# A change to a kernel

A Trainium2 kernel in raw Bass. Each change is traced through the code before it is run; then its result is given, and at the end why.

## The inputs

From the reference program:

~~~python
kernel_name = 'mk_adaln_d1_jaxref_r8_6d5e88'
~~~

The reference program's inputs, by name, type and shape:

~~~text
L0_attn_x: float32 [32, 256, 128]
L0_attn_Wq1: float32 [128, 128]
L0_attn_bq1: float32 [128]
L0_attn_Wk1: float32 [128, 128]
L0_attn_bk1: float32 [128]
L0_attn_Wk2: float32 [128, 128]
L0_attn_bk2: float32 [128]
L0_attn_Wproj: float32 [128, 128]
L0_attn_bproj: float32 [128]
L0_ffn_centroids: float32 [8, 128]
L0_ffn_ln_g: float32 [8, 128]
L0_ffn_ln_b: float32 [8, 128]
L0_ffn_W1: float32 [8, 128, 512]
L0_ffn_b1: float32 [8, 512]
L0_ffn_W2: float32 [8, 512, 128]
L0_ffn_b2: float32 [8, 128]
L0_c: float32 [32, 128]
L0_wmod: float32 [128, 768]
~~~

## The kernel

This version passes the check below. Parts that the changes do not touch are left out, as marked.

~~~python
import math
from contextlib import ExitStack
import numpy as np
import concourse.bass as bass
from concourse import mybir
P = 128
F32 = mybir.dt.float32
BF16 = mybir.dt.bfloat16
I32 = mybir.dt.int32
ALU = mybir.AluOpType
ACT = mybir.ActivationFunctionType
AX = mybir.AxisListType
LN_EPS = 1e-5
CUM_EPS = 1e-6
MA_SLOPE = 0.02
MA_K = 0.02
LN_SCALE = 2.0 ** -44
LN_SHIFT = -44 * 0.6931471805599453
def build_block(nc, x, Wq1, bq1, Wk1, bk1, Wk2, bk2, Wproj, bproj, centroids, ln_g, ln_b,
                W1, b1, W2, b2, cond, wmod, out):
    B, L, D = x.shape
    E, _, F = W1.shape
    T = B * L
    NT = T // P
    CS = 2
    CT = CS * L
    CN = CT // P
    NC = T // CT
    GT = 2 * CN
    NG = NT // GT
    FT = 2 * P
    FS = FT // P
    NJ = T // FT + E - 1
    FC = F // P
    RS = T + FT
    W = D + 1
    RW = W + 2 * D
    NV = 2 + FC
    XR = 8
    RR = 8
    UR = 12
    FR = 9
    IR = 16
    WR = 3
# ... lines 45 to 47 left out
    ISQ = float(D) ** -0.5
    KAPPA = MA_SLOPE * ISQ
    STEPS = NC + 6
# ... lines 51 to 53 left out
    rows_dram = nc.dram_tensor("expert_rows", (E * RS + FT, RW), F32, kind="Internal").ap()
    gates_dram = nc.dram_tensor("gates_rows", (2, B, D), F32, kind="Internal").ap()
    shift_dram = nc.dram_tensor("shift_rows", (3, B, D), BF16, kind="Internal").ap()
    with ExitStack() as ctx:
        def sb(name, shape, dt=F32):
            return ctx.enter_context(nc.sbuf_tensor(name, shape, dt))
        def sem(name):
            return ctx.enter_context(nc.semaphore(name))
# ... lines 62 to 64 left out
        bank = [ctx.enter_context(nc.psum_tensor(f"bank{i}", [P, 512], F32)) for i in range(8)]
        ps_t, ps_q, ps_k, ps_k2, ps_proj, ps_h, ps_gate, ps_rank = bank
        ident = sb("ident", [P, P])
        lower = sb("lower", [P, P], BF16)
# ... lines 69 to 88 left out
        w_raw = early[:, 0:4 * P].rearrange("p (n d) -> p n d", n=4)
        wT = sb("wT", [P, 4, P])
        bias_raw = sb("bias_raw", [P, 3])
        bias = sb("bias", [P, 3])
        cent_raw = sb("cent_raw", [E, D])
        centT = sb("centT", [P, E])
        cond_sb = sb("cond_sb", [B, D])
        cond_th = sb("cond_th", [B, D])
        cond_silu = sb("cond_silu", [B, D])
        condT = sb("condT", [P, B])
        wmod_sb = early[:, 4 * P:4 * P + 6 * D]
        mod = sb("mod", [P, 4, B])
        gate_raw = sb("gate_raw", [B, 2, D])
        gate_sign = sb("gate_sign", [B, 2, D])
        gate_abs = sb("gate_abs", [B, 2, D])
        gates = sb("gates", [B, 2, D])
        bproj_bc = sb("bproj_bc", [B, D])
        shift_f = sb("shift_f", [B, 3, D])
        shift_bf = sb("shift_bf", [B, 3, D], BF16)
        shift_in = sb("shift_in", [3, B, D], BF16)
        wg = sb("wg", [P, B, D])
        w2_all = sb("w2_all", [P, E, F])
        b2_bc = sb("b2_bc", [P, E, D])
        lnbias = sb("lnbias", [P, 1])
        epsv = sb("epsv", [P, 1])
# ... lines 114 to 120 left out
        def carve(shape):
            a, n = used[0], int(np.prod(shape))
            used[0] += n
            assert used[0] <= 12 * CT
            names = " ".join("abcd"[:len(shape)])
            return shared[:, a:a + n].rearrange(f"p ({names}) -> p {names}", **dict(zip("abcd", shape)))
# ... lines 127 to 129 left out
        SR = carve([CS, L])
# ... lines 131 to 186 left out
        IN_X = XR * CN * D // (FS * RW)
        full_x = x_flat[:, 0:IN_X * FS * RW].rearrange("p (k s w) -> p k s w", k=IN_X, s=FS)
        full_own = sb("full", [P, FR - IN_X, FS, RW])
        def full(m):
            k = m % FR
            return full_x[:, k, :, :] if k < IN_X else full_own[:, k - IN_X, :, :]
        w1_sb = early[:, :].rearrange("p (k f) -> p k f", k=WR)
        bbn = sb("bbn", [P, 4, FS, 6])
        bmv = sb("bmv", [P, 4, FS, 2])
        blnv = sb("blnv", [P, 4, FS])
        brstd = sb("brstd", [P, 4, FS])
        ids = sb("ids", [P, IR, FS], I32)
        s_x = [sem(f"x_in{i}") for i in range(XR)]
        s_w = sem("weights_in"); s_small = sem("small_in"); s_cent_in = sem("centroids_in")
        s_cond = sem("cond_in"); s_mod_in = sem("mod_in"); s_params = sem("params_in")
        s_experts = sem("experts_in"); s_b2 = sem("b2_in")
        s_gout = sem("gates_out"); s_shout = sem("shift_out"); s_ga = sem("ga_in"); s_shift = sem("shift_in")
        s_pad_out = sem("pads_out")
        s_ident = sem("ident_ready"); s_const = sem("constants"); s_iota = sem("iota_ready")
        s_pads = sem("pad_rows_ready"); s_dconst = sem("dve_constants")
        s_th = sem("cond_tanh"); s_silu = sem("cond_silu"); s_condp = sem("condT_psum"); s_condT = sem("condT_ready")
        s_modp = sem("mod_psum"); s_mod = sem("mod_ready"); s_gatep = sem("gates_psum"); s_gate = sem("gate_steps")
        s_wTp = sem("wT_psum"); s_wT = sem("wT_ready"); s_bias = sem("bias_ready")
        s_centp = sem("centT_psum"); s_cent = sem("centT_ready")
        s_wg = sem("wg_ready")
        s_bnx = sem("x_bn"); s_agx = sem("x_aggr"); s_vx = sem("x_var_eps"); s_rx = sem("x_rstd"); s_negm = sem("neg_mean")
        s_bnz = sem("z_bn"); s_agz = sem("z_aggr")
        s_lnv = sem("ln_var"); s_rstd = sem("rstd_ready")
        s_xh = sem("xh_ready"); s_xT = sem("xT_psum"); s_hT = sem("hT_ready")
# ... lines 216 to 228 left out
        s_scat = [sem(f"rows_scattered{i}") for i in range(RR)]
        s_total = sem("totals_psum"); s_plan = sem("plan_steps"); s_planned = sem("plan_ready")
        s_first = sem("first_counts_read"); s_done = sem("first_tiles_of_expert")
        s_parp = sem("params_psum"); s_par = sem("params_ready")
# ... lines 233 to 240 left out
        def wait(eng, s, value):
            if value > 0:
                eng.wait_ge(s, value)
        def in_a(c):
            return 0 <= c < NC
        def in_b(j):
            return 0 <= j < NJ
        def scattered(eng, c):
            wait(eng, s_scat[c % RR], 16 * CN * (c // RR))
        def expert_of(eng, j):
            return eng.value_load(plan[0:1, j, 0:1], min_val=0, max_val=E - 1)
        def of_expert(table, e, lo, hi):
            return table[:, bass.ds(e, 1), lo:hi].rearrange("p o d -> p (o d)")
        block = ctx.enter_context(nc.Block())
        @block.sync
        def _(sp):
            def load_x(c):
                sp.dma_start(x_in[:, c % XR, :, :], xt[:, c * CN:(c + 1) * CN, :]).then_inc(s_x[c % XR], 16)
            def seqs_of(which, lo, n):
                return (gates_dram[which, lo:lo + n, :].rearrange("s d -> (s d)").partition_broadcast(P)
                        .rearrange("p (s d) -> p s d", s=n))
            load_x(0)
            load_x(1)
            for n, w in enumerate((Wk1, Wq1, Wk2, Wproj)):
                sp.dma_start(w_raw[:, n, :], w).then_inc(s_w, 16)
            for c in range(2, 4):
                load_x(c)
            for n, v in enumerate((bk1, bq1, bk2)):
                sp.dma_start(bias_raw[:, n:n + 1], v.rearrange("(p o) -> p o", o=1)).then_inc(s_small, 16)
            sp.dma_start(bproj_bc[:, :], bproj.partition_broadcast(B)).then_inc(s_small, 16)
            for c in range(4, 6):
                load_x(c)
            sp.wait_ge(s_gate, 5)
            sp.dma_start(gates_dram.rearrange("g b d -> b g d"), gates[:, :, :]).then_inc(s_gout, 16)
            sp.wait_ge(s_gout, 16)
            sp.dma_start(wg[:, 0:4, :], seqs_of(0, 0, 4)).then_inc(s_ga, 16)
            sp.wait_ge(s_gate, 10)
            sp.dma_start(shift_dram.rearrange("g b d -> b g d"), shift_bf[:, :, :]).then_inc(s_shout, 16)
            sp.wait_ge(s_shout, 16)
            sp.dma_start(shift_in[:, :, :], shift_dram).then_inc(s_shift, 16)
            for c in range(6, 8):
                load_x(c)
            for s in range(4, B, 4):
                sp.wait_ge(s_ga, 16 * (s // 4))
                sp.dma_start(wg[:, s:s + 4, :], seqs_of(0, s, 4)).then_inc(s_ga, 16)
            weights = [(w2_all[:, :, f * D:(f + 1) * D], W2[:, f * P:(f + 1) * P, :].rearrange("e p d -> p e d"))
                       for f in range(FC)]
            def fill(c):
                scattered(sp, c)
                for t in range(L // P):
                    sp.dma_start(rows[:, c % RR, :, W + D:RW].rearrange("p (s t) d -> p s t d", s=CS)[:, :, t, :],
                                 seqs_of(1, c * CS, CS)).then_inc(s_fill[c % RR], 16)
            for c in range(NC + 1):
# ... lines 294 to 309 left out
                if 8 <= c <= 8 + E // 2:
                    for e in range(2 * (c - 8), min(2 * (c - 8) + 2, E + 1)):
                        sp.dma_start(rows_dram[e * RS:e * RS + FT, :].rearrange("(s p) w -> p s w", p=P),
                                     pad_rows[:, :, :]).then_inc(s_pad_out, 16)
            sp.wait_ge(s_gatep, 1)
            sp.wait_ge(s_pad_out, 16 * (E + 1))
            for k in range(RR):
# ... lines 317 to 340 left out
        def _(pool):
# ... lines 342 to 350 left out
            pool.affine_select(out=lower[:, :], in_=lower[:, :], compare_op=ALU.is_gt, fill=0.0,
                               base=0, pattern=[[1, P]], channel_multiplier=-1).then_inc(s_const, 1)
            pool.affine_select(out=upper[:, :], in_=upper[:, :], compare_op=ALU.is_ge, fill=0.0,
                               base=0, pattern=[[-1, P]], channel_multiplier=1).then_inc(s_const, 1)
            pool.iota(base_i[:, :, :], pattern=[[0, NT], [RS, E]], base=FT, channel_multiplier=0).then_inc(s_iota, 1)
# ... lines 356 to 360 left out
            def first_rstd(a):
                pool.wait_ge(s_agx, CN * (a + 1))
                pool.tensor_scalar(veps[:, a, :], mv[:, a, 0, :, 1], LN_EPS, None, ALU.add).then_inc(s_vx, 1)
                pool.wait_ge(s_vx, a + 1)
                pool.tensor_tensor(rstd[:, a, 0, :], veps[:, a, :], neg_half[:, :], ALU.pow).then_inc(s_rx, 1)
                pool.wait_ge(s_rx, a + 1)
            def normalise_x(a):
                if a >= 4:
                    pool.wait_ge(s_rstd, a - 3)
                pool.wait_ge(s_negm, a + 1)
                wait(pool, s_xT, a - 1)
                for t in range(CN):
                    pool.tensor_scalar(xh[:, a % 2, t, :], x_in[:, a % XR, t, :], negm[:, a, 0, t:t + 1],
                                       rstd[:, a, 0, t:t + 1], ALU.add, ALU.mult).then_inc(s_xh, 1)
            def normalise_z(y):
                pool.wait_ge(s_rstd, y + 3)
                pool.wait_ge(s_negm, y + 7)
                wait(pool, s_zT, y - 1)
                for t in range(CN):
                    pool.tensor_scalar(zz[:, y % 2, t, :], rows[:, y % RR, t, W:W + D], negm[:, y + 6, 1, t:t + 1],
                                       rstd[:, y + 6, 1, t:t + 1], ALU.add, ALU.mult).then_inc(s_zz, 1)
            def gate_weights(c):
                if c % 2 == 0:
                    pool.wait_ge(s_ga, 16 * (c // 2 + 1))
                if c == 0:
                    pool.wait_ge(s_wT, 2)
                pool.tensor_tensor(wg[:, CS * c:CS * c + CS, :], wg[:, CS * c:CS * c + CS, :],
                                   wT[:, 3:4, :].to_broadcast([P, CS, D]), ALU.mult).then_inc(s_wg, 1)
            def number_rows(c):
                scattered(pool, c)
                pool.tensor_copy(rows[:, c % RR, :, D:W].bitcast(I32),
                                 token_no[:, c * CN:(c + 1) * CN].unsqueeze(2)).then_inc(s_tok, 1)
            def scatter(c, tiles):
                if tiles[0] == 0:
                    pool.wait_ge(s_tok, c + 1)
                    pool.wait_ge(s_row, c + 1)
                    pool.wait_ge(s_fill[c % RR], 32 * (c // RR + 1))
                    pool.wait_ge(s_slot, c // 2 + 1)
                for t in tiles:
                    pool.indirect_dma_start(rows_dram, bass.IndirectOffsetOnAxis(
                        ap=slots[:, c * CN + t:c * CN + t + 1], axis=0),
                        rows[:, c % RR, t, :], None).then_inc(s_scat[c % RR], 16)
            for c in range(-3, NC - 1):
                a, y, s = c + 3, c - 2, c - 5
                if in_a(c - 2):
                    number_rows(c - 2)
                if in_a(a):
                    if a < 4:
                        first_rstd(a)
                    normalise_x(a)
                for m in {-1: (0, 1), 0: (2,), 1: (3, 4)}.get(c, (c + 3,) if c > 1 else ()):
                    if in_a(m):
                        gate_weights(m)
                if in_a(s) and c < NC - 3:
                    scatter(s, range(0, 2))
                if c == NC - 3:
                    scatter(s, range(0, CN))
                if c == NC - 2:
                    scatter(s, range(2, CN))
                if in_a(y):
                    normalise_z(y)
                if in_a(s) and c < NC - 3:
                    scatter(s, range(2, CN))
# ... lines 424 to 449 left out
            def take_ids(u):
                pool.wait_ge(s_full[u % FR], 16 * (u // FR + 1))
                if u == 0:
                    pool.wait_ge(s_dconst, 11)
                if u == N1:
                    pool.wait_ge(s_planned, 3)
                wait(pool, s_uout[(u - IR) % UR], 16 * FS * ((u - IR) // UR + 1))
                pool.tensor_tensor(ids[:, u % IR, :], full(u)[:, :, D:W].bitcast(I32)
                                   .rearrange("p s w -> p (s w)"), twice_i[:, u, :], ALU.add).then_inc(b_ids, 1)
            def store(u):
                k = u % UR
                pool.wait_ge(b_ids, u + 1)
                pool.wait_ge(b_u, u + 1)
                for t in range(FS):
                    pool.indirect_dma_start(out_rows, bass.IndirectOffsetOnAxis(ap=ids[:, u % IR, t:t + 1], axis=0),
                                            u_sb[:, k, t, :], None, bounds_check=T - 1,
                                            oob_is_err=False).then_inc(s_uout[k], 16)
# ... lines 467 to 482 left out
        def _(pe):
# ... lines 484 to 496 left out
            def gate_products():
                for n, part in enumerate((2, 5)):
                    mm = pe.matmul(ps_gate[0:B, n * D:(n + 1) * D], condT[:, :], wmod_sb[:, part * D:(part + 1) * D],
                                   start=True, stop=True)
                mm.then_inc(s_gatep, 1)
            def tables():
                pe.wait_ge(s_cent_in, 16)
                pe.transpose(ps_h[:, 0:E], cent_raw[:, :], ident[0:E, 0:E]).then_inc(s_centp, 1)
                pe.wait_ge(s_iota, 5)
                pe.wait_ge(s_const, 6)
                pe.matmul(ps_rank[:, :], ones_bf[0:1, :], base_bf[:, :, :].rearrange("p t e -> p (t e)"),
                          start=True, stop=True, skip_group_check=True)
# ... lines 509 to 522 left out
            def transposed(dst, src):
                for t in range(CN):
                    mm = pe.transpose(dst[:, t * P:(t + 1) * P], src(t), ident[:, :])
                return mm
            def turn_z(z):
                pe.wait_ge(s_zz, CN * (z + 1))
                if z < NC - 3:
                    wait(pe, s_hT, 2 * (z + 6) if z + 6 < NC else 2 * NC)
                else:
                    pe.wait_ge(s_Sc, NC)
                    pe.wait_ge(s_h2T, 2 * z)
                transposed(ps_t if z < NC - 3 else ps_k, lambda t: zz[:, z % 2, t, :]).then_inc(s_zT, 1)
            def logits(z):
                pe.wait_ge(s_h2T, 2 * (z + 1))
                if z == 0:
                    pe.wait_ge(s_cent, 1)
                    pe.wait_ge(s_gate, 1)
                wait(pe, s_rt, 4 * (z // 2))
                if z == 7:
                    pe.wait_ge(s_par, 1)
                for t in range(CN):
                    at = ((z % 2) * CN + t) * E
                    mm = pe.matmul(ps_gate[:, at:at + E], h2T[:, z % 2, t * P:(t + 1) * P], centT[:, :],
                                   start=True, stop=True)
                mm.then_inc(s_lg, 1)
                if z == 6:
                    pe.wait_ge(s_params, 48)
                    for n in range(NV):
                        mm = pe.transpose(ps_gate[:, GT * E + n * E:GT * E + (n + 1) * E],
                                          params[:, n * D:(n + 1) * D], ident[0:E, 0:E])
                    mm.then_inc(s_parp, 1)
            def turn_back(z):
                wait(pe, s_row, z)
                transposed(ps_h, lambda t: h2T[:, z % 2, t * P:(t + 1) * P]).then_inc(s_h2, 1)
            def keys(n):
                pe.wait_ge(s_hT, 2 * (n + 1))
                wait(pe, s_Sc, n)
                if n == 0:
                    pe.wait_ge(s_wT, 2)
                pe.matmul(ps_k[:, :], wT[:, 0, :], hT[:, n % 3, :, :].rearrange("p s l -> p (s l)"),
                          start=True, stop=True).then_inc(s_kp, 1)
            def queries(q):
                wait(pe, s_S2, q)
                pe.matmul(ps_k2[:, :], wT[:, 2, :], hT[:, q % 3, :, :].rearrange("p s l -> p (s l)"),
                          start=True, stop=True).then_inc(s_k2p, 1)
                wait(pe, s_M, q)
                pe.matmul(ps_q[:, :], wT[:, 1, :], hT[:, q % 3, :, :].rearrange("p s l -> p (s l)"),
                          start=True, stop=True).then_inc(s_qp, 1)
            for c in range(-3, NC):
# ... lines 572 to 574 left out
                if in_a(c):
                    wait(pe, s_x1, c)
                    if c == 0:
                        pe.wait_ge(s_mod, 4)
                        pe.wait_ge(s_shift, 16)
                    pe.matmul(ps_proj[:, :], ident[:, :], x_in[:, c % XR, :, :].rearrange("p t d -> p (t d)"),
                              start=True, stop=False)
                    pe.matmul(ps_proj[:, :].rearrange("p (s t d) -> p s t d", s=CS, t=L // P), ones_bf[0:3, :],
                              shift_in[:, CS * c:CS * c + CS, :].unsqueeze(2).to_broadcast([3, CS, L // P, D]),
                              start=False, stop=False)
                    pe.wait_ge(s_Oar, c + 1)
# ... lines 586 to 608 left out
                if in_a(a):
                    wait(pe, s_hT, 2 * a)
                    wait(pe, s_h2T, 2 * max(0, z + 1))
                    for t in range(CN):
                        if a == 0 or t == 0:
# ... lines 614 to 623 left out
            def hidden(j):
                pe.wait_ge(b_zT, j + 1)
                pe.wait_ge(s_w1[j % WR], 16 * (j // WR + 1))
                wait(pe, b_hidA, j)
                for f in range(FC):
                    if j == 0 and f == 2:
                        pe.wait_ge(s_x1, NC)
                    pe.matmul((ps_k2, ps_proj)[f // 2][:, (f % 2) * FT:(f % 2 + 1) * FT],
                              w1_sb[:, j % WR, f * P:(f + 1) * P], zT[:, j % 2, :], start=True, stop=True
                              ).then_inc(b_l1, 1)
            def turn_tile(n):
                pe.wait_ge(b_z, FS * (n + 1))
                wait(pe, b_zT, n)
                pe.wait_ge(s_h2T, 2 * (NC - 3))
                for t in range(FS):
                    mm = pe.transpose(ps_t[:, t * P:(t + 1) * P], bz[:, n % 2, t, :], ident[:, :])
                mm.then_inc(b_zTp, 1)
            def expert_out(o):
                e = expert_of(pe, o)
                k = o % 2
                wait(pe, b_bias, o - 1)
                pe.wait_ge(b_hidA, o + 1)
                for t in range(FS):
                    for f in range(FC):
                        mm = pe.matmul((ps_q, ps_k)[k][:, t * D:(t + 1) * D], hid[:, k, f, t * P:(t + 1) * P],
                                       of_expert(w2_all, e, f * D, (f + 1) * D),
                                       start=(f == 0), stop=(f == FC - 1))
                mm.then_inc(b_y, 1)
# ... lines 652 to 681 left out
        def _(act):
# ... lines 683 to 685 left out
            act.wait_ge(s_cond, 16)
            act.activation(cond_th[:, :], cond_sb[:, :], ACT.Tanh, scale=0.5).then_inc(s_th, 1)
            act.dma_start(cent_raw[:, :], centroids).then_inc(s_cent_in, 16)
            act.wait_ge(s_condp, 1)
            act.activation(condT[:, :], ps_h[:, 0:B], ACT.Copy, scale=0.5).then_inc(s_condT, 1)
            act.wait_ge(s_wTp, 1)
            act.activation(wT[:, 0:3, :], ps_q[:, 0:3 * P].rearrange("p (n d) -> p n d", n=3), ACT.Copy
                           ).then_inc(s_wT, 1)
            act.activation(wT[:, 3, :], ps_q[:, 3 * P:], ACT.Copy, scale=0.25 * KAPPA).then_inc(s_wT, 1)
            act.wait_ge(s_small, 16 * 4)
            act.copy(bias[:, 0:1], bias_raw[:, 0:1]).then_inc(s_bias, 1)
            act.mul(bias[:, 1:2], bias_raw[:, 1:2], 0.5).then_inc(s_bias, 1)
# ... lines 698 to 701 left out
            def sum_of(o):
                act.wait_ge(s_proj, o + 1)
                scattered(act, o)
                act.activation(rows[:, o % RR, :, W:W + D], ps_proj[:, :].rearrange("p (t d) -> p t d", t=CN),
                               ACT.Copy).then_inc(s_x1, 1)
            def turned_z(z):
                act.wait_ge(s_zT, z + 1)
                wait(act, s_h2, z - 1)
                src = ps_t if z < NC - 3 else ps_k
                for s in range(CS):
                    act.activation(h2T[:, z % 2, s * L:(s + 1) * L], src[:, s * L:(s + 1) * L], ACT.Identity,
                                   bias=mod[:, 2, z * CS + s:z * CS + s + 1],
                                   scale=mod[:, 3, z * CS + s:z * CS + s + 1]).then_inc(s_h2T, 1)
            def rows_of(z):
                act.wait_ge(s_h2, z + 1)
                act.activation(rows[:, z % RR, :, 0:D], ps_h[:, :].rearrange("p (t d) -> p t d", t=CN),
                               ACT.Copy).then_inc(s_row, 1)
            def rstd_of(y):
                i = y + 6
                act.wait_ge(s_agz, CN * (y + 1))
                act.activation(lnv[:, i, 1, :], mv[:, i, 1, :, 1], ACT.Ln, bias=epsv[:, :]).then_inc(s_lnv, 1)
                act.wait_ge(s_lnv, y + 3)
                act.activation(rstd[:, i, 1, :], lnv[:, i, 1, :], ACT.Exp, scale=-0.5).then_inc(s_rstd, 1)
            def turned_x(n):
                act.wait_ge(s_xT, n + 1)
                wait(act, s_E, n - 2)
                for s in range(CS):
                    act.activation(hT[:, n % 3, s, :], ps_t[:, s * L:(s + 1) * L], ACT.Identity,
                                   bias=mod[:, 0, n * CS + s:n * CS + s + 1],
                                   scale=mod[:, 1, n * CS + s:n * CS + s + 1]).then_inc(s_hT, 1)
            def logs(q):
                act.wait_ge(s_Kc, q + 1)
                wait(act, s_SR, q - 1)
                act.activation(lnK[:, q % 2, :, :], Kc[:, :, :], ACT.Ln, scale=LN_SCALE, bias=epsk[:, :]
                               ).then_inc(s_ln, 1)
            def inverse(q):
                act.wait_ge(s_ln, q + 1)
                act.activation(lnK[:, q % 2, :, :], lnK[:, q % 2, :, :], ACT.Exp, scale=-1.0,
                               bias=lnbias[:, :]).then_inc(s_R, 1)
            def exps(n):
                act.wait_ge(s_kp, n + 1)
                act.activation(ps_k[:, :], ps_k[:, :], ACT.Exp, bias=bias[:, 0:1]).then_inc(s_K, 1)
            def tanhs(q):
                act.wait_ge(s_k2p, q + 1)
                act.activation(ps_k2[:, :], ps_k2[:, :], ACT.Tanh, bias=bias[:, 2:3],
                               scale=0.5 * MA_K * ISQ).then_inc(s_t2, 1)
                act.wait_ge(s_qp, q + 1)
                act.activation(ps_q[:, :], ps_q[:, :], ACT.Tanh, bias=bias[:, 1:2], scale=0.5).then_inc(s_tq, 1)
            for c in range(-2, NC):
                n, q, z, y, o = c + 2, c + 1, c - 3, c - 2, c - 1
                i = c + 4
                if c == NC - 1:
                    act.preload_act_table_set("natural_log_exp_and_others")
                    rstd_of(NC - 3)
                if in_a(n) and n != 1:
                    turned_x(n)
                if in_a(o):
                    sum_of(o)
                if in_a(z):
                    turned_z(z)
                if in_a(q):
                    logs(q)
                kinds = slice(0 if in_a(i) else 1, 2 if in_a(y) else 1)
                if 0 <= c < NC - 1:
                    if in_a(i):
                        act.wait_ge(s_agx, CN * (i + 1))
                    if in_a(y):
                        act.wait_ge(s_agz, CN * (y + 1))
                    act.activation(lnv[:, i, kinds, :], mv[:, i, kinds, :, 1], ACT.Ln, bias=epsv[:, :]
# ... lines 771 to 776 left out
                if 0 <= c < NC - 1:
                    act.wait_ge(s_lnv, c + 1)
                    act.activation(rstd[:, i, kinds, :], lnv[:, i, kinds, :], ACT.Exp, scale=-0.5
                                   ).then_inc(s_rstd, 1)
                if in_a(n):
# ... lines 782 to 784 left out
                if c == 9:
                    act.wait_ge(s_parp, 1)
                    act.activation(par[:, :, :], ps_gate[:, GT * E:(GT + NV) * E].rearrange("p (v e) -> p v e", v=NV),
                                   ACT.Copy).then_inc(s_par, 1)
                if in_a(q) and q > 0:
# ... lines 790 to 793 left out
            def relu(j, e, f):
                act.wait_ge(b_l1, FC * j + (2, 2, 4, 4)[f])
                r = act.activation(hid[:, j % 2, f, :], (ps_k2, ps_proj)[f // 2][:, (f % 2) * FT:(f % 2 + 1) * FT],
                                   ACT.Relu, bias=par[:, 2 + f, bass.ds(e, 1)])
                if f == FC - 1:
                    r.then_inc(b_hidA, 1)
            def rstd_of_tile(v):
                act.wait_ge(b_aggr, FS * (v + 1))
                wait(act, b_rstd, v - 3)
                act.activation(blnv[:, v % 4, :], bmv[:, v % 4, :, 1], ACT.Ln, bias=epsv[:, :]).then_inc(b_lnv, 1)
                act.wait_ge(b_lnv, v + 1)
                wait(act, b_z, FS * (v - 3))
                act.activation(brstd[:, v % 4, :], blnv[:, v % 4, :], ACT.Exp, scale=-0.5).then_inc(b_rstd, 1)
            def norm_of_expert(n):
                if n == N1:
                    act.wait_ge(s_planned, 2)
                e = expert_of(act, n)
                act.wait_ge(b_zTp, n + 1)
                wait(act, b_l1, FC * (n - 1))
                act.activation(zT[:, n % 2, :], ps_t[:, 0:FT], ACT.Identity, bias=par[:, 1, bass.ds(e, 1)],
                               scale=par[:, 0, bass.ds(e, 1)]).then_inc(b_zT, 1)
            act.wait_ge(s_par, 1)
            act.wait_ge(s_planned, 1)
# ... lines 817 to 838 left out
        def _(dve):
# ... lines 840 to 851 left out
            def x_stats(a, t):
                if t == 0:
                    dve.wait_ge(s_x[a % XR], 16 * (a // XR + 1))
                    wait(dve, s_agx, CN * a)
                dve.bn_stats(xbn[:, t, :], x_in[:, a % XR, t, :]).then_inc(s_bnx, 1)
            def x_means(a, t):
                if t == 0:
                    dve.wait_ge(s_bnx, CN * (a + 1))
                dve.bn_aggr(mv[:, a, 0, t, :], xbn[:, t, :]).then_inc(s_agx, 1)
            def z_stats(o, t):
                if t == 0:
                    dve.wait_ge(s_x1, o + 1)
                    wait(dve, s_agz, CN * o)
                dve.bn_stats(zbn[:, t, :], rows[:, o % RR, t, W:W + D]).then_inc(s_bnz, 1)
            def z_means(o, t):
                if t == 0:
                    dve.wait_ge(s_bnz, CN * (o + 1))
                dve.bn_aggr(mv[:, o + 6, 1, t, :], zbn[:, t, :]).then_inc(s_agz, 1)
            def route(g, step):
                lg = ps_gate[:, 0:GT * E].rearrange("p (t e) -> p t e", e=E)
                if step == 0:
                    dve.wait_ge(s_lg, 2 * (g + 1))
                    wait(dve, s_rt, 4 * g)
                    dve.tensor_reduce(top[:, :], lg, AX.X, ALU.max).then_inc(s_rt, 1)
                if step == 1:
                    dve.wait_ge(s_rt, 4 * g + 1)
# ... lines 878 to 888 left out
                if step == 4:
# ... lines 890 to 892 left out
                    dve.scalar_tensor_tensor(out=onehot[:, g % 2, :, :],
                                             in0=pick[:, :].unsqueeze(2).to_broadcast([P, GT, E]), scalar=-1.0,
                                             in1=expert_no[:, :, :], op0=ALU.min, op1=ALU.is_equal).then_inc(s_oh, 1)
            def place(g, step):
                if step == 0:
                    dve.wait_ge(s_rank, g + 1)
                    dve.wait_ge(s_oh, g + 1)
                    wait(dve, s_slot, g)
                    dve.tensor_tensor(slot_m[:, :, :], ps_rank[:, g * GT * E:(g + 1) * GT * E]
                                      .rearrange("p (t e) -> p t e", e=E), onehot[:, g % 2, :, :],
                                      ALU.mult).then_inc(s_sm, 1)
                if step == 1:
                    dve.wait_ge(s_sm, g + 1)
                    dve.tensor_reduce(slots[:, g * GT:(g + 1) * GT], slot_m[:, :, :], AX.X, ALU.add).then_inc(s_slot, 1)
            def k_sum(q):
                dve.wait_ge(s_K, q + 1)
                wait(dve, s_ln, q)
                dve.tensor_tensor_scan(Kc[:, :, :].rearrange("p s l -> p (s l)"), seq_mask[:, :], ps_k[:, :], 0.0,
                                       ALU.mult, ALU.add).then_inc(s_Kc, 1)
            def kv(q):
                dve.wait_ge(s_hT, 2 * (q + 1))
                dve.wait_ge(s_Kc, q + 1)
                dve.tensor_tensor(ps_k[:, :], ps_k[:, :], hT[:, q % 3, :, :].rearrange("p s l -> p (s l)"),
                                  ALU.mult).then_inc(s_KV, 1)
            def kv_sum(q):
                dve.wait_ge(s_KV, q + 1)
                wait(dve, s_SR, q)
                dve.tensor_tensor_scan(Sc[:, :, :].rearrange("p s l -> p (s l)"), seq_mask[:, :], ps_k[:, :], 0.0,
                                       ALU.mult, ALU.add).then_inc(s_Sc, 1)
            def ratio(c):
                dve.wait_ge(s_R, c + 1)
                dve.wait_ge(s_Sc, c + 1)
                wait(dve, s_Oar, c)
                dve.tensor_tensor(SR[:, :, :], Sc[:, :, :], lnK[:, c % 2, :, :], ALU.mult).then_inc(s_SR, 1)
            def o_ar(c):
                dve.wait_ge(s_tq, c + 1)
                dve.wait_ge(s_SR, c + 1)
                wait(dve, s_proj, c - 1)
                wait(dve, s_E, c - 1)
                dve.scalar_tensor_tensor(out=Oar[:, c % 2, :, :].rearrange("p s l -> p (s l)"), in0=ps_q[:, :],
                                         scalar=1.0, in1=SR[:, :, :].rearrange("p s l -> p (s l)"), op0=ALU.add,
                                         op1=ALU.mult).then_inc(s_Oar, 1)
            def error(c):
                dve.wait_ge(s_Oar, c + 1)
                wait(dve, s_KE, c)
                dve.scalar_tensor_tensor(out=Ep[:, :, 0:L - 1], in0=Oar[:, c % 2, :, 0:L - 1], scalar=-0.25 * KAPPA,
                                         in1=hT[:, c % 3, :, 1:L], op0=ALU.mult, op1=ALU.add).then_inc(s_E, 1)
            def gated_error(c):
                dve.wait_ge(s_E, c + 1)
                dve.wait_ge(s_t2, c + 1)
                k2 = ps_k2[:, :].rearrange("p (s l) -> p s l", s=CS)[:, :, 0:L - 1]
                dve.scalar_tensor_tensor(out=k2, in0=k2, scalar=1.0, in1=Ep[:, :, 0:L - 1], op0=ALU.add,
                                         op1=ALU.mult).then_inc(s_KE, 1)
            def error_sum(c):
                dve.wait_ge(s_KE, c + 1)
                wait(dve, s_M, c)
                dve.tensor_tensor_scan(S2[:, :, :].rearrange("p s l -> p (s l)"), seq_mask[:, :], ps_k2[:, :], 0.0,
                                       ALU.mult, ALU.add).then_inc(s_S2, 1)
            def o_ma(c):
                dve.wait_ge(s_S2, c + 1)
                wait(dve, s_proj, c - 1)
                dve.scalar_tensor_tensor(out=Mp[:, c % 2, :, 1:L + 1], in0=ps_q[:, :].rearrange("p (s l) -> p s l", s=CS),
                                         scalar=1.0, in1=S2[:, :, :], op0=ALU.add, op1=ALU.mult).then_inc(s_M, 1)
            def x_all(a):
                for t in range(CN):
                    x_stats(a, t)
                for t in range(CN):
                    x_means(a, t)
                minus_means(a, True, False)
            def minus_means(i, x, z):
                if x:
                    dve.wait_ge(s_agx, CN * (i + 1))
                if z:
                    dve.wait_ge(s_agz, CN * (i - 5))
                k = slice(0 if x else 1, 2 if z else 1)
                dve.tensor_scalar(negm[:, i, k, :], mv[:, i, k, :, 0], -1.0, None, ALU.mult).then_inc(s_negm, 1)
            dve.wait_ge(s_th, 1)
            dve.scalar_tensor_tensor(out=cond_silu[:, :], in0=cond_th[:, :], scalar=1.0, in1=cond_sb[:, :],
                                     op0=ALU.add, op1=ALU.mult).then_inc(s_silu, 1)
            x_all(0)
            x_all(1)
            dve.wait_ge(s_modp, 1)
            for n in range(4):
                dve.tensor_scalar(mod[:, n, :], ps_proj[:, n * B:(n + 1) * B], float(n % 2), None,
                                  ALU.add).then_inc(s_mod, 1)
            x_all(2)
            dve.wait_ge(s_gatep, 1)
            dve.tensor_copy(gate_raw[:, :, :], ps_gate[0:B, 0:2 * D].rearrange("p (g d) -> p g d", g=2)
                            ).then_inc(s_gate, 1)
            dve.wait_ge(s_gate, 1)
            dve.tensor_scalar(gate_sign[:, :, :], gate_raw[:, :, :], 0.0, 2.0, ALU.is_ge, ALU.mult).then_inc(s_gate, 1)
            dve.scalar_tensor_tensor(out=gate_abs[:, :, :], in0=gate_raw[:, :, :], scalar=-1.0,
                                     in1=gate_raw[:, :, :], op0=ALU.mult, op1=ALU.max).then_inc(s_gate, 1)
            dve.wait_ge(s_gate, 3)
            dve.tensor_scalar(gate_abs[:, :, :], gate_abs[:, :, :], 0.25, None, ALU.max).then_inc(s_gate, 1)
            dve.wait_ge(s_gate, 4)
            dve.scalar_tensor_tensor(out=gates[:, :, :], in0=gate_sign[:, :, :], scalar=-1.0,
                                     in1=gate_abs[:, :, :], op0=ALU.add, op1=ALU.mult).then_inc(s_gate, 1)
            def shift_steps():
                dve.wait_ge(s_gate, 5)
                dve.wait_ge(s_small, 16 * 4)
                dve.tensor_tensor(shift_f[:, 0, :], gates[:, 0, :], bproj_bc[:, :], ALU.mult).then_inc(s_gate, 1)
                for n in range(2):
                    dve.wait_ge(s_gate, 6 + 2 * n)
                    dve.tensor_copy(shift_bf[:, n, :], shift_f[:, n, :]).then_inc(s_gate, 1)
                    dve.wait_ge(s_gate, 7 + 2 * n)
                    sub = dve.tensor_tensor(shift_f[:, n + 1, :], shift_f[:, n, :], shift_bf[:, n, :], ALU.subtract)
                    if n == 0:
                        sub.then_inc(s_gate, 1)
                sub.then_inc(s_plan, 1)
                dve.wait_ge(s_plan, 1)
                dve.tensor_copy(shift_bf[:, 2, :], shift_f[:, 2, :]).then_inc(s_gate, 1)
            step = [1]
            def ready():
                dve.wait_ge(s_plan, step[0])
            def made(ins):
                step[0] += 1
                ins.then_inc(s_plan, 1)
            def tiles_by(t, n):
                return t[:, 0:n].unsqueeze(2).to_broadcast([P, n, E])
            def experts_by(t, n, m):
                return t[:, 0:m].unsqueeze(1).to_broadcast([P, n, m])
            def plan_first(part):
                ready()
                if part == 0:
                    dve.wait_ge(s_rank, G1)
                    dve.wait_ge(s_iota, 15)
                    dve.tensor_tensor(count_f[:, :], ps_rank[:, G1 * GT * E:(G1 * GT + 1) * E], region[:, 0:E],
                                      ALU.subtract).then_inc(s_first, 1)
                    dve.wait_ge(s_first, 1)
                if part == 1:
                    made(dve.tensor_copy(count_i[:, :], count_f[:, :]))
                if part == 2:
                    made(dve.tensor_scalar(tiles_i[:, :], count_i[:, :], FT.bit_length() - 1, None,
                                           ALU.arith_shift_right))
                if part == 3:
# ... lines 1029 to 1034 left out
                if part == 6:
                    made(dve.tensor_tensor(past[:, 0:N1, :], tiles_by(tile_no, N1), experts_by(tiles_end, N1, E),
                                           ALU.is_ge))
                if part == 7:
                    made(dve.tensor_reduce(tile_e[:, 0:N1], past[:, 0:N1, :], AX.X, ALU.add))
# ... lines 1040 to 1051 left out
                if part == 13:
                    made(dve.tensor_tensor(done[:, :], tiles_f[:, :], tiles_end[:, :], ALU.subtract))
                if part == 14:
                    made(dve.scalar_tensor_tensor(out=done[:, :], in0=done[:, :], scalar=float(N1), in1=tiles_f[:, :],
# ... lines 1056 to 1058 left out
            def counts_up_to(g):
                dve.wait_ge(s_rank, g)
                dve.tensor_copy(end_b[:, :], ps_rank[:, g * GT * E:(g * GT + 1) * E]).then_inc(s_first, 1)
            def plan_rest(part):
# ... lines 1063 to 1101 left out
                if part == 14:
                    made(dve.tensor_tensor(to_last[:, :], limit[:, 1:E + 1], limit[:, 0:E], ALU.subtract))
                if part == 15:
                    made(dve.tensor_tensor(is_l[:, :, :], past[:, :, :], experts_by(to_last, N2, E), ALU.mult))
# ... lines 1106 to 1114 left out
                if part == 20:
                    dve.tensor_scalar(plan[:, N1:NJ, 0], tile_e[:, :], float(E - 1), None, ALU.min
                                      ).then_inc(s_planned, 1)
                if part == 21:
                    made(dve.tensor_tensor(again[:, :], row_a[:, :], row_g[:, :], ALU.subtract))
                if part == 22:
                    made(dve.tensor_tensor(twice[:, :, :], again[:, :].unsqueeze(2).to_broadcast([P, N2, FS]),
                                           part_no[:, :].unsqueeze(1).to_broadcast([P, N2, FS]), ALU.is_gt))
                if part == 23:
                    dve.wait_ge(s_planned, 2)
                    dve.tensor_scalar(twice_i[:, N1:NJ, :], twice[:, :, :], float(T), None, ALU.mult
                                      ).then_inc(s_planned, 1)
            def tile_stats(n):
                dve.wait_ge(s_full[n % FR], 16 * (n // FR + 1))
                for t in range(FS):
                    dve.bn_stats(bbn[:, n % 4, t, :], full(n)[:, t, 0:D]).then_inc(b_bn, 1)
            def tile_means(n):
                dve.wait_ge(b_bn, FS * (n + 1))
                wait(dve, b_z, FS * (n - 3))
                wait(dve, b_lnv, n - 3)
                for t in range(FS):
                    dve.bn_aggr(bmv[:, n % 4, t, :], bbn[:, n % 4, t, :]).then_inc(b_aggr, 1)
            def normalise_tile(z):
                dve.wait_ge(b_rstd, z + 1)
                wait(dve, b_zTp, z - 1)
                for t in range(FS):
                    dve.tensor_scalar(bz[:, z % 2, t, :], full(z)[:, t, 0:D], bmv[:, z % 4, t, 0:1],
                                      brstd[:, z % 4, t:t + 1], ALU.subtract, ALU.mult).then_inc(b_z, 1)
            ahead = 5
            k_sum(0)
            kv(0)
            kv_sum(0)
            x_all(3)
            ratio(0)
            shift_steps()
            o_ar(0)
            error(0)
            gated_error(0)
            error_sum(0)
            o_ma(0)
            k_sum(1)
            kv(1)
            kv_sum(1)
            x_all(4)
            x_all(5)
            for c in range(1, NC):
                q, o = c + 1, c - 1
# ... lines 1162 to 1335 left out
_INS = ['L0_attn_x', 'L0_attn_Wq1', 'L0_attn_bq1', 'L0_attn_Wk1', 'L0_attn_bk1', 'L0_attn_Wk2', 'L0_attn_bk2',
        'L0_attn_Wproj', 'L0_attn_bproj', 'L0_ffn_centroids', 'L0_ffn_ln_g', 'L0_ffn_ln_b', 'L0_ffn_W1',
        'L0_ffn_b1', 'L0_ffn_W2', 'L0_ffn_b2', 'L0_c', 'L0_wmod']
_OUTS = [((32, 256, 128), 'float32')]
def kernel(**inputs):
# ... lines 1341 to 1346 left out
    for name in _INS:
        a = _np.ascontiguousarray(inputs[name])
        arrays[f"in_{name}_dram"] = a
        args.append(nc.dram_tensor(f"in_{name}_dram", a.shape, _mybir.dt.from_np(a.dtype), kind="ExternalInput").ap())
    for i, (shape, dtype) in enumerate(_OUTS):
        dt = _mybir.dt.from_np(_np.dtype(dtype))
        args.append(nc.dram_tensor(f"out_{i}_dram", shape, dt, kind="ExternalOutput").ap())
# ... lines 1354 to 1358 left out
~~~

## The check

Each version is built for the chip and then run in the instruction-level simulator with its race detector on. The run must end, and the outputs must be finite and agree with the reference within bounds. A version can fail by a data race, a semaphore race, a deadlock, NaN or inf, wrong values, a read of memory that it has not written, or a refusal by the build. The simulator fills memory that was never written with NaN and refuses most reads of bytes that still belong to an earlier tile.

## Change 1, to the kernel above

~~~diff
--- before.py
+++ after.py
@@ -98,7 +98,6 @@
         condT = sb("condT", [P, B])
         wmod_sb = early[:, 4 * P:4 * P + 6 * D]
         mod = sb("mod", [P, 4, B])
-        gate_raw = sb("gate_raw", [B, 2, D])
         gate_sign = sb("gate_sign", [B, 2, D])
         gate_abs = sb("gate_abs", [B, 2, D])
         gates = sb("gates", [B, 2, D])
@@ -200,7 +199,7 @@
         s_w = sem("weights_in"); s_small = sem("small_in"); s_cent_in = sem("centroids_in")
         s_cond = sem("cond_in"); s_mod_in = sem("mod_in"); s_params = sem("params_in")
         s_experts = sem("experts_in"); s_b2 = sem("b2_in")
-        s_gout = sem("gates_out"); s_shout = sem("shift_out"); s_ga = sem("ga_in"); s_shift = sem("shift_in")
+        s_gout = sem("gates_out"); s_shout = sem("shift_out"); s_ga = sem("ga_in"); s_abs = sem("gate_abs"); s_split = sem("shift_steps"); s_shift = sem("shift_in")
         s_pad_out = sem("pads_out")
         s_ident = sem("ident_ready"); s_const = sem("constants"); s_iota = sem("iota_ready")
         s_pads = sem("pad_rows_ready"); s_dconst = sem("dve_constants")
@@ -270,11 +269,11 @@
             sp.dma_start(bproj_bc[:, :], bproj.partition_broadcast(B)).then_inc(s_small, 16)
             for c in range(4, 6):
                 load_x(c)
-            sp.wait_ge(s_gate, 5)
+            sp.wait_ge(s_gate, 2)
             sp.dma_start(gates_dram.rearrange("g b d -> b g d"), gates[:, :, :]).then_inc(s_gout, 16)
             sp.wait_ge(s_gout, 16)
             sp.dma_start(wg[:, 0:4, :], seqs_of(0, 0, 4)).then_inc(s_ga, 16)
-            sp.wait_ge(s_gate, 10)
+            sp.wait_ge(s_split, 6)
             sp.dma_start(shift_dram.rearrange("g b d -> b g d"), shift_bf[:, :, :]).then_inc(s_shout, 16)
             sp.wait_ge(s_shout, 16)
             sp.dma_start(shift_in[:, :, :], shift_dram).then_inc(s_shift, 16)
@@ -386,6 +385,18 @@
                     pool.wait_ge(s_wT, 2)
                 pool.tensor_tensor(wg[:, CS * c:CS * c + CS, :], wg[:, CS * c:CS * c + CS, :],
                                    wT[:, 3:4, :].to_broadcast([P, CS, D]), ALU.mult).then_inc(s_wg, 1)
+            def shift_split():
+                pool.wait_ge(s_gate, 2)
+                pool.wait_ge(s_small, 16 * 4)
+                pool.tensor_tensor(shift_f[:, 0, :], gates[:, 0, :], bproj_bc[:, :], ALU.mult).then_inc(s_split, 1)
+                for n in range(2):
+                    pool.wait_ge(s_split, 1 + 2 * n)
+                    pool.tensor_copy(shift_bf[:, n, :], shift_f[:, n, :]).then_inc(s_split, 1)
+                    pool.wait_ge(s_split, 2 + 2 * n)
+                    pool.tensor_tensor(shift_f[:, n + 1, :], shift_f[:, n, :], shift_bf[:, n, :], ALU.subtract
+                                       ).then_inc(s_split, 1)
+                pool.wait_ge(s_split, 5)
+                pool.tensor_copy(shift_bf[:, 2, :], shift_f[:, 2, :]).then_inc(s_split, 1)
             def number_rows(c):
                 scattered(pool, c)
                 pool.tensor_copy(rows[:, c % RR, :, D:W].bitcast(I32),
@@ -408,6 +419,8 @@
                     if a < 4:
                         first_rstd(a)
                     normalise_x(a)
+                if c == -1:
+                    shift_split()
                 for m in {-1: (0, 1), 0: (2,), 1: (3, 4)}.get(c, (c + 3,) if c > 1 else ()):
                     if in_a(m):
                         gate_weights(m)
@@ -536,7 +549,7 @@
                 pe.wait_ge(s_h2T, 2 * (z + 1))
                 if z == 0:
                     pe.wait_ge(s_cent, 1)
-                    pe.wait_ge(s_gate, 1)
+                    pe.wait_ge(s_gate, 2)
                 wait(pe, s_rt, 4 * (z // 2))
                 if z == 7:
                     pe.wait_ge(s_par, 1)
@@ -755,6 +768,10 @@
                     rstd_of(NC - 3)
                 if in_a(n) and n != 1:
                     turned_x(n)
+                if c == -2:
+                    act.wait_ge(s_gate, 1)
+                    act.activation(gate_abs[:, :, :], ps_gate[0:B, 0:2 * D].rearrange("p (g d) -> p g d", g=2), ACT.Abs,
+                                   scale=2.0).then_inc(s_abs, 1)
                 if in_a(o):
                     sum_of(o)
                 if in_a(z):
@@ -977,34 +994,15 @@
                                   ALU.add).then_inc(s_mod, 1)
             x_all(2)
             dve.wait_ge(s_gatep, 1)
-            dve.tensor_copy(gate_raw[:, :, :], ps_gate[0:B, 0:2 * D].rearrange("p (g d) -> p g d", g=2)
-                            ).then_inc(s_gate, 1)
+            dve.tensor_scalar(gate_sign[:, :, :], ps_gate[0:B, 0:2 * D].rearrange("p (g d) -> p g d", g=2), 0.0, -0.5,
+                              ALU.is_ge, ALU.add).then_inc(s_gate, 1)
             dve.wait_ge(s_gate, 1)
-            dve.tensor_scalar(gate_sign[:, :, :], gate_raw[:, :, :], 0.0, 2.0, ALU.is_ge, ALU.mult).then_inc(s_gate, 1)
-            dve.scalar_tensor_tensor(out=gate_abs[:, :, :], in0=gate_raw[:, :, :], scalar=-1.0,
-                                     in1=gate_raw[:, :, :], op0=ALU.mult, op1=ALU.max).then_inc(s_gate, 1)
-            dve.wait_ge(s_gate, 3)
-            dve.tensor_scalar(gate_abs[:, :, :], gate_abs[:, :, :], 0.25, None, ALU.max).then_inc(s_gate, 1)
-            dve.wait_ge(s_gate, 4)
-            dve.scalar_tensor_tensor(out=gates[:, :, :], in0=gate_sign[:, :, :], scalar=-1.0,
-                                     in1=gate_abs[:, :, :], op0=ALU.add, op1=ALU.mult).then_inc(s_gate, 1)
-            def shift_steps():
-                dve.wait_ge(s_gate, 5)
-                dve.wait_ge(s_small, 16 * 4)
-                dve.tensor_tensor(shift_f[:, 0, :], gates[:, 0, :], bproj_bc[:, :], ALU.mult).then_inc(s_gate, 1)
-                for n in range(2):
-                    dve.wait_ge(s_gate, 6 + 2 * n)
-                    dve.tensor_copy(shift_bf[:, n, :], shift_f[:, n, :]).then_inc(s_gate, 1)
-                    dve.wait_ge(s_gate, 7 + 2 * n)
-                    sub = dve.tensor_tensor(shift_f[:, n + 1, :], shift_f[:, n, :], shift_bf[:, n, :], ALU.subtract)
-                    if n == 0:
-                        sub.then_inc(s_gate, 1)
-                sub.then_inc(s_plan, 1)
-                dve.wait_ge(s_plan, 1)
-                dve.tensor_copy(shift_bf[:, 2, :], shift_f[:, 2, :]).then_inc(s_gate, 1)
-            step = [1]
+            dve.wait_ge(s_abs, 1)
+            dve.scalar_tensor_tensor(out=gates[:, :, :], in0=gate_abs[:, :, :], scalar=0.5, in1=gate_sign[:, :, :],
+                                     op0=ALU.max, op1=ALU.mult).then_inc(s_gate, 1)
+            step = [0]
             def ready():
-                dve.wait_ge(s_plan, step[0])
+                wait(dve, s_plan, step[0])
             def made(ins):
                 step[0] += 1
                 ins.then_inc(s_plan, 1)
@@ -1146,7 +1144,6 @@
             kv_sum(0)
             x_all(3)
             ratio(0)
-            shift_steps()
             o_ar(0)
             error(0)
             gated_error(0)
~~~

### Trace

1. The diff, hunk by hunk.
 - Allocation: `gate_raw` goes; [32, 2, 128] fp32 is 1 KiB per partition freed.
 - Semaphores: `s_abs` and `s_split` are added.
 - Sync: the `gates_dram` store waits `s_gate` 2 instead of 5; the `shift_dram` store waits `s_split` 6 instead of `s_gate` 10.
 - GpSimd: `shift_split()` defined, called at `c == -1` after `normalise_x(2)` and before `gate_weights(0)`. It touches `gates`, `bproj_bc`, `shift_f`, `shift_bf`.
 - TensorE: `logits(0)` waits `s_gate` 2 instead of 1.
 - ScalarE: at `c == -2`, after `turned_x(0)`, an `ACT.Abs` from `ps_gate` to `gate_abs`.
 - VectorE: six gate instructions become two; `shift_steps` and its call go; `step` starts at 0 and `ready()` uses `wait`.

2. Is the arithmetic the same? Old: sign2 = 2 or 0, minus 1 gives ±1, times max(|r|, 0.25). New: `0.0, -0.5, ALU.is_ge, ALU.add` gives +0.5 or -0.5; `ACT.Abs, scale=2.0` gives |2r|; `scalar=0.5 ... op0=ALU.max, op1=ALU.mult` gives max(2|r|, 0.5) times ±0.5. For r = 0.1: 0.5 × 0.5 = 0.25, old 0.25. For r = -3: 6 × -0.5 = -3, old -3. For r = 0 both give +0.25. Scaling by powers of two adds no rounding. Equal.

3. For the gates, `ps_gate` now has two reading engines. The PSUM page of the Trainium skill says ScalarE and VectorE reads of one bank and quadrant collide. VectorE's `gate_sign` instruction reads `ps_gate[0:B, 0:2 * D]` and raises `s_gate` to 1 on completion; ScalarE does `act.wait_ge(s_gate, 1)` before reading. VectorE then reads only `gate_abs` and `gate_sign`, both SBUF. The reads are therefore serial. ScalarE's `s_gate` 1 also implies `s_gatep` 1, since VectorE passed that wait first, so the matmul is done.

4. The next writer of the bank is `logits(0)`, which waits `s_gate` 2. That value comes from the `gates` instruction, which follows `dve.wait_ge(s_abs, 1)`. So the ScalarE read is complete before the matmul. With the old threshold of 1 it would have been open; the changed line closes it. `par` transposes and `route` come later, `route` on `s_lg`.

5. VectorE operands: the `gates` instruction reads `gate_sign` from the preceding VectorE instruction. `dve.wait_ge(s_gate, 1)` covers that write, as the VectorE page requires for a same-engine read after write. `gate_abs` is covered by `s_abs`. All three sit at partitions 0..31, so both SBUF inputs start in one quadrant. `s_gate` now ends at 2, and the printed waits on it are 1, 2 and 2, 2. Any wait on `s_gate` in the omitted lines cannot be seen.

6. ScalarE operand: PSUM fp32 in, SBUF fp32 out, immediate scale and no table beyond `Abs`. The ScalarE page lists abs among the fillers of every set. Legal.

7. `shift_split` by hand. Start: `s_gate` 2 and `s_small` 64 (three biases plus `bproj_bc`, 4 × 16; all four issued by Sync before its `s_gate` wait). Multiply raises `s_split` to 1. n = 0: wait 1, copy to 2, wait 2, subtract to 3. n = 1: wait 3, copy to 4, wait 4, subtract to 5. Then wait 5, copy to 6. Every read after write has its wait, and only one increment is outstanding at a time. `shift_f[:, 0..2]` and `shift_bf[:, 0..2]` are all written before `s_split` 6, where Sync stores `shift_bf`.

8. Is each GpSimd operand legal? `gates`, `bproj_bc`, `shift_f`, `shift_bf` are SBUF; none is PSUM. The subtract mixes fp32 and bf16 inputs; the GPSIMD page says the ordinary elementwise path computes in fp32, and names no equal-dtype demand. The fp32 to bf16 copy is a plain conversion. Even a differing rounding would be absorbed by the three-term residual split.

9. Can the new waits close a cycle? Pool at `c == -1` (a = 2) has done `normalise_x(0..2)`, needing `s_negm` 3 from `x_all(2)`, before VectorE's gate code. It then waits `s_gate` 2, needing `s_abs`, needing ScalarE past `turned_x(0)`, needing `s_xT` 1 from `normalise_x(0)` at Pool `c == -3`. No link returns to Pool work after the call. `s_mod` comes from VectorE before `x_all(2)`. Sync waits `s_gate` 2, stores, loads `wg[0:4]` without waiting on Pool, then waits `s_split` 6. Pool's `gate_weights(0)` follows `shift_split` and wants `s_ga` 16, already issued. Loads 6 and 7 follow, and neither Pool at -1 nor VectorE up to the gates needs them.

10. What of ScalarE waiting for `s_gate` 1, thus for `gate_products()`? Its call site is left out. VectorE already needed `s_gatep` before `k_sum(0)`. A cycle would need PE to place the call behind ScalarE work after `turned_x(0)`, such as `s_hT` 4; `turned_x(1)` is also in omitted lines. Printed dependencies of the products are `condT` and `wmod_sb` only, both early. Nothing printed makes a cycle, but this point stays unverified.

11. TensorE at `c == 0` waits `s_shift` 16, now fed by Pool. `shift_split` needs no PE result of `c >= 0`. VectorE's `o_ar(0)` no longer waits for the split, and reads nothing from it.

12. Removed block and `s_plan`: `sub.then_inc(s_plan, 1)` goes and `step = [1]` becomes `[0]`. First `ready()` has value 0, and `wait` skips it. Part 0 orders `count_f` with `s_first`; part 1 makes `s_plan` 1 and step 1; part 2 waits 1. Counts agree throughout, each one lower. An omitted absolute wait on `s_plan` cannot be seen. The dropped `s_small` wait on VectorE guarded only `bproj_bc`, now guarded on Pool; ScalarE keeps its own.

13. Weighing: no printed line fails. The riskiest new access is ScalarE's read of `ps_gate`, closed by `act.wait_ge(s_gate, 1)` on one side and `pe.wait_ge(s_gate, 2)` through `s_abs` on the other. The residual risk is a hang through the unseen place of `gate_products()`. The forecast is a pass.

Verdict before the run: it passes the check (chance of passing: 87 in 100).

### Result

The version passed the check.

## Why change 1 passed

A near version failed with a data race:

~~~text
PsumBankConflict: PSUM bank conflict (core 0): Activation READ(bank6) and the earlier DVE READ(bank6) both use PSUM bank 6, partitions 0-31, and nothing orders them: the earlier instruction is DVE instruction #44 and engine Activation is only synchronized with DVE instructions through #34.
Prior Instruction I-8634 : DVE TensorScalarPtr wait:S[gates_psum]>=1 out=[dt.float32@gate_sign_set:[[256, 32], [1, 256]]] in=[dt.float32@bank6_set:[[512, 32], [1, 256]], 0, -0.5] op0=AluOpType.is_ge reverse0=False op1=AluOpType.add reverse1=False apply_transpose=False is_tensor_scalar_addr=False is_scalar_tensor_tensor=False is_tensor_tensor_scan=False negate_second_output=False  update:S[gate_steps]++1
[cut]
~~~

From that version to this one:

~~~diff
--- before.py
+++ after.py
@@ -770,5 +770,5 @@
                     turned_x(n)
                 if c == -2:
-                    act.wait_ge(s_gatep, 1)
+                    act.wait_ge(s_gate, 1)
                     act.activation(gate_abs[:, :, :], ps_gate[0:B, 0:2 * D].rearrange("p (g d) -> p g d", g=2), ACT.Abs,
                                    scale=2.0).then_inc(s_abs, 1)
~~~

The easiest place to break is PSUM bank 6, `ps_gate`, which two engines now read for the gates: VectorE's `gate_sign` instruction and ScalarE's `ACT.Abs`. Both touch partitions 0 to 31. The PSUM page of the Trainium skill gives the rule: two engines may not access one bank and quadrant at once, reads against reads included. The checker's message applies it too.

In the near version ScalarE waited `s_gatep` 1, the wait VectorE also has. That orders both reads after the matmul but not against each other. The message names this pair: an Activation READ of bank6 and the earlier DVE READ, instruction #44 (I-8634), while Activation was synchronized with DVE only through #34.

Now ScalarE has `act.wait_ge(s_gate, 1)`, and that first increment comes from the `gate_sign` instruction itself, so the Abs starts after VectorE's read. The wait also implies `s_gatep` 1, because VectorE passed that first.

The remaining hand-offs hold. `dve.wait_ge(s_gate, 1)` covers `gate_sign`, `dve.wait_ge(s_abs, 1)` covers `gate_abs`, and `s_gate` 2 therefore means both bank reads are done. In the old kernel VectorE's copy to `gate_raw` was the only gate read of the bank. The chip effect of the near version was not run; the skill page reports an error and wrong data for such collisions.

The trace in hindsight. The forecast was right, and step 3 decided it. Step 1 is false: "six gate instructions become two"; five were removed, as the old `s_gate` 5 confirms. Step 5 is false: "1, 2 and 2, 2"; the printed waits are two at 1 (ScalarE, VectorE) and three at 2 (Sync, GpSimd, TensorE). Step 4 is false: "it would have been open"; `logits(0)` also waits `s_h2T` 2, whose data descends from the projection that TensorE starts after `s_shift` 16, itself behind `s_split` 6, `s_gate` 2 and `s_abs` 1. Steps 5, 10 and 12 left doubts over omitted lines; the pass settles, in the simulator, that no hidden wait or placement of `gate_products()` hangs it.

To carry over. When a second engine begins reading a PSUM bank and quadrant that another already reads, check that one read waits for the other's completion, directly on a semaphore raised by the other or through a chain of waits over another engine; a shared wait on the producing matmul does not order the two.
